# A change to a kernel

A Trainium2 kernel in raw Bass. Each change is traced through the code before it is run; then its result is given, and at the end why.

## The inputs

The reference program's inputs, by name, type and shape:

~~~text
x: float32 [64, 32, 512]
cond_128: float32 [64, 128]
fside_S_0: float32 [32]
L0_cond_W0: float32 [128, 128]
L0_cond_b0: float32 [128]
L0_cond_W1: float32 [128, 128]
L0_cond_b1: float32 [128]
L0_cond_W2: float32 [128, 8]
L0_cond_b2: float32 [8]
L0_cond_weight: float32 [8, 32, 32, 1]
L0_cond_bias_k: float32 [8, 32]
L0_attn_in_proj_w: float32 [10304, 512]
L0_attn_conv_weight: float32 [6144, 4]
L0_attn_conv_bias: float32 [6144]
L0_attn_dt_bias: float32 [64]
L0_attn_A_log: float32 [64]
L0_attn_D: float32 [64]
L0_attn_norm_weight: float32 [4096]
L0_attn_out_proj_w: float32 [512, 4096]
L0_cond2_weight: float32 [32, 8, 9]
L0_cond2_c_weight: float32 [32, 128]
L0_ffn_weight: float32 [512, 512]
L0_ffn_bias: float32 [512]
L0_ffn_centroids: float32 [64, 512]
L0_ffn_assignments: int32 [512]
~~~

## The kernel

This version passes the check below. Parts that the changes do not touch are left out, as marked.

~~~python
from contextlib import ExitStack
import concourse.bass as bass
from concourse import mybir
from concourse.alu_op_type import AluOpType as ALU
F32 = mybir.dt.float32
FR = mybir.dt.float32r
I32 = mybir.dt.int32
ACT = mybir.ActivationFunctionType
AX = mybir.AxisListType
NT = 16
NS = 32
XP = 520
# ... lines 13 to 19 stand in the diff
        self.items, self.book = [], book
    def wait(self, kind, key):
        self.items.append(("wait", kind, key))
    def op(self, fn, kind=None, key=None, step=1):
        if kind is not None:
            events = self.book.setdefault(kind, {})
            assert key not in events, (kind, key)
            events[key] = (len(events) + 1) * step
        self.items.append(("op", fn, kind, step))
    def emit(self, eng, sems):
        seen = {}
        for it in self.items:
            if it[0] == "wait":
                v = self.book[it[1]][it[2]]
                if seen.get(it[1], 0) < v:
                    eng.wait_ge(sems[it[1]], v)
                    seen[it[1]] = v
            else:
# ... lines 38 to 45 stand in the diff
            return ctx.enter_context(nc.sbuf_tensor(name, shape, dt))
        acc = sb("acc", [128, NT, XP])
        xh = sb("xh", [128, 4, 1024], FR)
        xl = sb("xl", [128, 4, 1024], FR)
        wh = sb("wh", [128, 10, 512], FR)
        wl = sb("wl", [128, 10, 512], FR)
        oh = sb("oh", [128, 4, 512], FR)
        ol = sb("ol", [128, 4, 512], FR)
        yh = sb("yh", [128, 2, 512], FR)
        yl = sb("yl", [128, 2, 512], FR)
        uf = sb("uf", [128, 128], FR)
        avh = yh[:, :, :].rearrange("p b t -> p (b t)")
        avl = yl[:, :, :].rearrange("p b t -> p (b t)")
        ah = sb("ah", [128, 8, 64], FR)
# ... lines 60 to 63 left out
        rw = sb("rw", [128, RW, 512])
        ro = sb("ro", [128, RO, 512])
        pb = sb("pb", [128, 2, 512])
        cb = sb("cb", [128, 2, 512])
        big = sb("big", [128, 9216])
        xs = big[:, 0:2048].rearrange("p (j t) -> p j t", j=4)
        gate = big[:, 2048:4096].rearrange("p (j t) -> p j t", j=4)
        xsd = big[:, 4096:6144].rearrange("p (j t) -> p j t", j=4)
# ... lines 72 to 74 left out
        dtx = sb("dtx", [128, 2, 512])
        Lt = sb("Lt", [128, 1024])
        gmt = sb("gmt", [128, 2, 128])
        y = sb("y", [128, 2, 512])
        yq = sb("yq", [128, 512])
        yg = sb("yg", [128, 512])
# ... lines 81 to 84 left out
        mh = sb("mh", [128, 2])
        C = sb("C", [128, C_END])
        P = sb("P", [128, P_END])
        AW = sb("AW", [128, NT, 32])
        agb = sb("agb", [64, 32])
        bd = sb("bd", [128, 128])
# ... lines 91 to 99 stand in the diff
        PS = ctx.enter_context(nc.psum_tensor("PS", [128, 8, 512], F32))
        PP, PT, PG, PY, PO = (0, 1), 2, 3, (4, 5), (6, 7)
        book = {}
        pe, act, dve, pool, sp = (Queue(book) for _ in range(5))
        ident = C[:, C_ID:C_ID + 128]
        f = lambda a: a.bitcast(F32)
        def bc(a, *shape):
            return a.to_broadcast(list(shape))
        sp.op(lambda e: e.dma_start(gin_t, gin), "ld_g", 0, 16)
        sp.op(lambda e: e.dma_start(C[:, :], cst), "ld_c", 0, 16)
        sp.op(lambda e: e.dma_start(P[:, :], prm), "ld_p", 0, 16)
        wb = pb[:, 0, 0:256].rearrange("p (o k) -> p o k", o=32)
        b2t, bkt = sm[:, 0:8], pb[0:8, 1, 0:32]
        sp.op(lambda e: e.dma_start(b2t, b2), "ld_b2", 0, 16)
# ... lines 114 to 119 stand in the diff
        def load_w(u, m):
            q = 10 * u + m
            if q >= RW:
                qq = q - RW
                sp.wait("w_lo", (qq // 10, qq % 10))
                sp.wait("w_hi", (qq // 10, qq % 10))
            sp.op(lambda e: e.dma_start(rw[:, q % RW, :], w_in[(10 * (u % 8) + m)]), f"ld_w{q % RW}", (u, m), 16)
        def load_o(u, j):
            q = 4 * u + j
            if q >= RO:
                qq = q - RO
# ... lines 131 to 145 stand in the diff
            if u >= 1:
                act.wait("proj", (2 * u - 1, m))
            act.op(lambda e: e.copy(wh[:, m, :], rw[:, q % RW, :]), "w_hi", (u, m))
        def split_w_lo(u, m):
            q = 10 * u + m
            pool.wait("w_hi", (u, m))
            pool.op(lambda e: e.tensor_tensor(wl[:, m, :], rw[:, q % RW, :], f(wh[:, m, :]), ALU.subtract), "w_lo", (u, m))
        def split_o_hi(u, j):
            q, c = 4 * u + j, P_NW + 4 * (u % 8) + j
            act.wait(f"ld_o{q % RO}", (u, j))
            if u >= 1:
                act.wait("O", (2 * u - 1, 3))
            act.op(lambda e: e.mul(oh[:, j, :], ro[:, q % RO, :], P[:, c:c + 1]), "o_hi", (u, j))
# ... lines 159 to 172 left out
        W0, W1, eT, W2 = gin_t[:, 0:128], gin_t[:, 128:256], gin_t[:, 256:320], gin_t[:, 320:328]
# ... lines 174 to 188 left out
        dve.op(lambda e: e.tensor_tensor(lg, PS[0:64, PT, 0:8], b2t, ALU.add), "sx", 0)
        dve.wait("sx", 0)
        dve.op(lambda e: e.tensor_reduce(nm1, lg, AX.X, ALU.max, negate=True), "sx", 1)
        act.wait("sx", 1)
# ... lines 193 to 195 left out
        dve.wait("sx", 2)
        dve.op(lambda e: e.tensor_scalar(att, eb, rc1, None, ALU.mult), "sx", 3)
        dve.wait("sx", 3)
# ... lines 199 to 202 left out
        pe.wait("sx", 4)
# ... lines 204 to 209 left out
        dve.op(lambda e: e.tensor_copy(big[:, 4096:4224], PS[:, PY[0], 0:128]), "mx", 0)
        dve.wait("mix", 1)
        dve.op(lambda e: e.tensor_copy(attT, PS[0:8, PY[1], 0:64]), "mx", 1)
        pe.wait("mx", 1)
        pe.op(lambda e: e.matmul(PS[0:64, PG, 64:96], attT, bkt, start=True, stop=True), "mix", 2)
        dve.wait("mix", 2)
        dve.op(lambda e: e.tensor_copy(agb[:, :], PS[0:64, PG, 64:96]), "mx", 2)
        dve.wait("ld_wb", 0)
        dve.wait("mx", 0)
        for c in range(4):
            tmp = big[:, 1024 * c:1024 * c + 1024].rearrange("p (t o k) -> p t o k", t=4, o=32)
            dve.op(lambda e, c=c, tmp=tmp: e.tensor_tensor(
                tmp, bc(attr[:, 4 * c:4 * c + 4, :].rearrange("p t (o k) -> p t o k", o=1), 128, 4, 32, 8),
# ... lines 223 to 228 stand in the diff
        act.op(lambda e: e.activation(s4[64:128, 1:2], s4[64:128, 0:1], ACT.Exp), "rate", 0)
        dve.wait("rate", 0)
        dve.wait("sc", 3)
        dve.op(lambda e: e.tensor_scalar(scol[64:128, 0:1], s4[64:128, 1:2], -1.0, None, ALU.mult), "al", 1)
        act.wait("ld_wd", 0)
        act.op(lambda e: e.copy(wdh[:, :], cb[:, 0, :]), "wd", 0)
        dve.wait("wd", 0)
        dve.op(lambda e: e.tensor_tensor(wdl[:, :], cb[:, 0, :], f(wdh[:, :]), ALU.subtract), "wdl", 0)
        def X_dve(T):
            if T >= 1:
                dve.wait("X", T - 1)
            dve.wait("aw", T // 4)
            dve.op(lambda e: e.tensor_tensor(
                bd[:, :].rearrange("p (b o) -> p b o", b=4), bc(AW[:, T:T + 1, :], 128, 4, 32),
                bc(C[:, C_B4:C_B4 + 4].rearrange("p (b o) -> p b o", o=1), 128, 4, 32), ALU.mult), "bd", T)
            dve.wait("mx", 2)
            dve.op(lambda e: e.tensor_tensor(
                ab[:, :].rearrange("p (b o) -> p b o", b=4), bc(agb[:, :].rearrange("p (u o) -> p u o", u=1), 64, 4, 32),
                bc(C[0:64, C_ID + 4 * T:C_ID + 4 * T + 4].rearrange("p (b o) -> p b o", o=1), 64, 4, 32), ALU.mult), "ab", T)
        def X_pe(T, free):
# ... lines 249 to 253 left out
            for k in range(4):
                pe.op(lambda e, k=k: e.matmul(PS[:, PT, 128 * k:128 * k + 128], acc[:, T, 4 + 128 * k:132 + 128 * k],
                                              bd[:, :], start=True, stop=False))
                fn = lambda e, k=k: e.matmul(PS[:, PT, 128 * k:128 * k + 128], C[0:64, C_ONE:C_ONE + 128], ab[:, :],
                                             start=False, stop=True)
                pe.op(fn, "X", T) if k == 3 else pe.op(fn)
        def X_split(T, dst_h=None):
            a = 128 * (T % 8)
            src = PS[:, PT, :].rearrange("p (k t) -> p k t", k=4)
            act.wait("X", T)
            act.op(lambda e: e.copy(xh[:, :, a:a + 128], src), "xh", T)
            dve.wait("xh", T)
            dve.op(lambda e: e.tensor_tensor(xl[:, :, a:a + 128], src, f(xh[:, :, a:a + 128]), ALU.subtract), "xl", T)
        def D_pe(b):
# ... lines 268 to 270 left out
            pe.wait("xl", 4 * b + 3)
            n = 0
            for k in range(4):
                for w, v in ((wdh, xh), (wdh, xl), (wdl, xh)):
                    fn = lambda e, k=k, w=w, v=v, n=n: e.matmul(PS[:, PT, :], w[:, 128 * k:128 * k + 128], v[:, k, a:a + 512],
                                                                start=(n == 0), stop=(n == 11))
                    pe.op(fn, "D", b) if n == 11 else pe.op(fn)
                    n += 1
        v0, v1, v2, v3 = y[:, 0, :], y[:, 1, :], yq[:, :], yg[:, :]
        def D_chain(b, n=None):
            st = [0]
            def step(fn):
                dve.op(fn, "dch", (b, st[0]))
# ... lines 284 to 289 stand in the diff
                act.wait("yl", (n - 1, 3))
                act.wait("ys1", (n - 1, 3))
            act.op(lambda e: e.activation(v0, PS[:, PT, :], ACT.Identity, bias=P[:, P_DTB:P_DTB + 1]), "dv", b)
            dve.wait("dv", b)
            step(lambda e: e.scalar_tensor_tensor(out=v1, in0=v0, scalar=-1.0, in1=v0, op0=ALU.mult, op1=ALU.min))
# ... lines 295 to 297 left out
            step(lambda e: e.tensor_scalar(v1, v2, 2.0, None, ALU.add))
            step(lambda e: e.reciprocal(v3, v1))
            step(lambda e: e.tensor_tensor(v1, v2, v3, ALU.mult))
            step(lambda e: e.tensor_tensor(v2, v1, v1, ALU.mult))
# ... lines 302 to 309 left out
        def DT_pe(b, free):
            pe.wait("dsp", b)
            pe.wait("dv", b)
            for w in free:
                pe.wait(*w)
            for i in range(4):
                fn = lambda e, i=i: e.transpose(PS[:, PO[0], 128 * i:128 * i + 128], v1[:, 128 * i:128 * i + 128], ident)
                pe.op(fn, "DT", b) if i == 3 else pe.op(fn)
        def DT_split(b):
            a = 4 * (b % 2)
            src = PS[:, PO[0], :].rearrange("p (i c) -> p i c", i=4)
            act.wait("DT", b)
            act.op(lambda e: e.copy(dtt[:, a:a + 4, :], src[:, :, 0:64]), "dtt", b)
            act.op(lambda e: e.copy(ah[:, a:a + 4, :], src[:, :, 64:128]), "ah", b)
            dve.wait("ah", b)
            dve.op(lambda e: e.tensor_tensor(al[:, a:a + 4, :], src[:, :, 64:128], f(ah[:, a:a + 4, :]), ALU.subtract), "alo", b)
# ... lines 326 to 328 left out
        def proj(n, m):
# ... lines 330 to 332 left out
            pe.wait("w_lo", (u, m))
            pe.wait("xl", 4 * (2 * half + tb) + 3)
            if q >= 2:
                pe.wait("ev", divmod(q - 2, 10))
            bank = PP[q % 2]
            i = 0
            for k in range(4):
                for w, v in ((wh, xh), (wh, xl), (wl, xh)):
                    fn = lambda e, k=k, w=w, v=v, i=i: e.matmul(PS[:, bank, :], w[:, m, 128 * k:128 * k + 128],
# ... lines 342 to 344 left out
        def evac(n, m):
            half, g, tb = who(n)
            q = 10 * n + m
            bank = PP[q % 2]
            act.wait("proj", (n, m))
            if m < 6:
                z = 6 * n + m
                if z >= 2:
                    act.wait("tap", (*divmod(z - 2, 6), 2))
                    act.wait("silu", divmod(z - 2, 6))
                c = 6 * g + m
                if z == 0:
                    act.wait("mx", 1)
# ... lines 358 to 364 left out
            else:
                if n >= 1:
                    act.wait("yg", (n - 1, 3))
                act.op(lambda e: e.activation(gate[:, m - 6, :], PS[:, bank, :], ACT.Silu), "ev", (n, m))
        def taps(n, m):
            half, g, tb = who(n)
            z, c = 6 * n + m, 6 * g + m
            cv = cb[:, z % 2, :].rearrange("p (s t) -> p s t", t=32)
# ... lines 373 to 381 left out
        def silu(n, m):
            z = 6 * n + m
            act.wait("tap", (n, m, 2))
            if m < 2:
                if n >= 1:
                    act.wait("G", (n - 1, 3))
                dst = (Bs, Cs)[m]
            else:
                if n >= 1:
                    act.wait("T", (n - 1, 3))
                    act.wait("xsd", (n - 1, 3))
                dst = xs[:, m - 2, :]
            act.op(lambda e: e.activation(dst, cb[:, z % 2, :], ACT.Silu), "silu", (n, m))
        def xsd_op(n, j):
            half, g, tb = who(n)
            act.wait("silu", (n, 2 + j))
# ... lines 398 to 401 left out
        def av(n):
# ... lines 403 to 405 left out
            pool.wait("ah", b)
            pool.wait("alo", b)
# ... lines 408 to 414 left out
        def seg(n):
# ... lines 416 to 418 left out
            if n == 0:
                pe.wait("alo", 0)
            for r in range(2):
                if n >= 1:
                    pe.wait("acc", (n - 1, 2 + r))
# ... lines 424 to 426 left out
        def expo(n):
            for r in range(2):
                act.wait("seg", (n, r))
                if n >= 1:
                    act.wait("M", (n - 1, 3))
                act.op(lambda e, r=r: e.activation(Lt[:, 512 * r:512 * r + 512], PS[:, PO[r], :], ACT.Exp), "L", (n, r))
        def A(n, i):
            z, a = 4 * n + i, 128 * i
            if i == 0 and n in block_at:
                pe.wait("dv", block_at[n])
            for m in range(6):
                pe.wait("silu", (n, m))
            if z >= 1:
                pe.wait("dtx", divmod(z - 1, 4))
            if z == 0:
                pe.wait("alo", 0)
            for j in range(4):
                fn = lambda e, j=j: e.transpose(PS[:, PT, 128 * j:128 * j + 128], xs[:, j, a:a + 128], ident)
                pe.op(fn, "T", (n, i)) if j == 3 else pe.op(fn)
            pe.wait(*shared[0])
            shared[0] = ("Gm", (n, i))
            pe.op(lambda e: e.matmul(PS[:, PG, 128 * (i % 2):128 * (i % 2) + 128], Bs[:, a:a + 128], Cs[:, a:a + 128],
                                     start=True, stop=True), "G", (n, i))
        def A_dve(n, i):
            half, g, tb = who(n)
            z, r = 4 * n + i, i % 2
            dve.wait("T", (n, i))
            dve.wait("dtt", 2 * half + tb)
            if z >= 2:
                dve.wait("Y", divmod(z - 2, 4))
            dve.op(lambda e: e.tensor_tensor(
                dtx[:, r, :].rearrange("p (h c) -> p h c", h=8), PS[:, PT, :].rearrange("p (h c) -> p h c", h=8),
                bc(dtt[:, 4 * tb + i, 8 * g:8 * g + 8].rearrange("p (h o) -> p h o", o=1), 128, 8, 64), ALU.mult), "dtx", (n, i))
            dve.wait("G", (n, i))
            if z >= 2:
                dve.wait("M", divmod(z - 2, 4))
            dve.op(lambda e: e.tensor_tensor(gmt[:, r, :], PS[:, PG, 128 * r:128 * r + 128], C[:, C_GM:C_GM + 128], ALU.mult),
                   "Gm", (n, i))
        def M_dve(n, i):
            r = i % 2
            if i >= 2 or n >= 1:
                dve.wait("Y", divmod(4 * n + i - 2, 4))
            dve.wait("L", (n, i // 2))
            dve.wait("Gm", (n, i))
            dve.op(lambda e: e.tensor_tensor(
                Mb[:, r], bc(Lt[:, 256 * i:256 * i + 256].rearrange("p (h o t) -> p h o t", h=8, o=1), 128, 8, 4, 32),
                bc(gmt[:, r, :].rearrange("p (o q t) -> p o q t", o=1, q=4), 128, 8, 4, 32), ALU.mult), "M", (n, i))
        def Y(n, i):
            z, r = 4 * n + i, i % 2
            pe.wait("M", (n, i))
            pe.wait("dtx", (n, i))
            if z >= 2:
                pe.wait("y", divmod(z - 2, 4))
            for h in range(8):
                c = 64 * (h % 2)
                fn = lambda e, h=h, c=c: e.matmul(PS[c:c + 64, PY[r], 128 * (h // 2):128 * (h // 2) + 128],
                                                  dtx[:, r, 64 * h:64 * h + 64], Mb[:, r, h], start=True, stop=True)
                pe.op(fn, "Y", (n, i)) if h == 7 else pe.op(fn)
        def y_dve(n, i):
            z, r, a = 4 * n + i, i % 2, 128 * i
            dve.wait("Y", (n, i))
            for j in range(4):
                dve.wait("xsd", (n, j))
# ... lines 490 to 493 left out
            if z >= 2:
                dve.wait("yq", divmod(z - 2, 4))
                dve.wait("yg", divmod(z - 2, 4))
# ... lines 497 to 507 left out
        def y_act(n, i):
# ... lines 509 to 515 left out
            act.wait("yg", (n, i))
# ... lines 517 to 520 left out
        def y_pool(n, i):
            z, r = 4 * n + i, i % 2
            pool.wait("yq", (n, i))
# ... lines 524 to 530 left out
            pool.wait("yh", (n, i))
# ... lines 532 to 546 left out
        def rstd_pool(n, i):
# ... lines 548 to 550 left out
            if z >= 4:
                pool.wait("acc", divmod(z - 4, 4))
            pool.op(lambda e: e.tensor_tensor(rs[:, i:i + 1], vr[:, i:i + 1], mh[:, 0:1], ALU.pow), "rs", (n, i))
        def O(n, i):
            z, r, u = 4 * n + i, i % 2, n // 2
            pe.wait("yh", (n, i))
# ... lines 557 to 560 left out
            if i == 0 and n in block_at:
                pe.wait("ah", block_at[n])
                pe.wait("alo", block_at[n])
            if z >= 2:
                pe.wait("acc", divmod(z - 2, 4))
            q = 0
            for j in range(4):
                for v, w in ((yh, oh), (yh, ol), (yl, oh)):
                    fn = lambda e, j=j, v=v, w=w, q=q: e.matmul(PS[:, PO[r], :], v[:, r, 128 * j:128 * j + 128], w[:, j, :],
                                                                start=(q == 0), stop=(q == 11))
                    pe.op(fn, "O", (n, i)) if q == 11 else pe.op(fn)
                    q += 1
        def add_out(n, i):
            half, g, tb = who(n)
            T, r = 8 * half + 4 * tb + i, i % 2
            dve.wait("O", (n, i))
            dve.wait("rs", (n, i))
            dve.wait("X", T)
            if n >= 2 and g >= 1:
# ... lines 580 to 604 stand in the diff
            real, prev = n < NS, n >= 1
# ... lines 606 to 622 stand in the diff
                        rstd_dve(n - 1, m - 2)
# ... lines 624 to 636 stand in the diff
                    if m < 6:
                        taps(n, m)
                    if 1 <= m <= 6:
                        silu(n, m - 1)
                    if m == 6:
                        xsd_op(n, 0)
# ... lines 643 to 654 stand in the diff
                    if m == 5:
                        D_pe(b)
                        D_chain(b, n)
                if prev:
                    if m <= 2:
                        Y(n - 1, m + 1)
# ... lines 661 to 663 left out
                if real:
# ... lines 665 to 667 left out
                    if m >= 7:
                        A(n, m - 7)
                    if m == 9:
                        Y(n, 0)
                        if b is not None:
                            DT_pe(b, [("L", (n, 0))])
# ... lines 674 to 791 stand in the diff
            r = T % 2
            banks = (PY, PO)[r]
            lgt = PS[:, banks[1], 224:288]
            nm, sx, rc = s4[:, 2 + r:3 + r], s4[:, 4 + r:5 + r], s4[:, 6 + r:7 + r]
            d = spots[T]
            dve.wait("ff", T)
            if T >= 1:
                dve.wait("fn", T - 1)
                dve.wait("q", T - 1)
            dve.op(lambda e: e.tensor_reduce(s4[:, 0:1], lgt, AX.X, ALU.max), "fm", T)
            dve.wait("fm", T)
            dve.op(lambda e: e.tensor_scalar(nm, s4[:, 0:1], -10.0, None, ALU.mult), "fn", T)
            act.wait("fn", T)
            if T >= 2:
                act.wait("pm", T - 2)
                act.wait("qm", T - 2)
# ... lines 808 to 822 stand in the diff
            dve.wait("pp", T)
            dve.wait("pm", T - 1)
            dve.op(lambda e: e.tensor_tensor(pmx[:, :], pmx[:, :], ex[:, r, :], ALU.max), "pm", T)
# ... lines 826 to 840 stand in the diff
        dve.op(lambda e: e.tensor_reduce(sm[:, 40:41], PS[0:64, PT, 0:128], AX.X, ALU.max), "cs", 0)
        dve.wait("cs", 0)
        dve.op(lambda e: e.tensor_scalar(csel, bc(sm[:, 40:41], 64, 128), 0.01, None, ALU.is_gt), "cs", 1)
        pe.wait("cs", 1)
# ... lines 845 to 870 stand in the diff
        block.sync(lambda e: sp.emit(e, sems))
        block.tensor(lambda e: pe.emit(e, sems))
        block.scalar(lambda e: act.emit(e, sems))
        block.vector(lambda e: dve.emit(e, sems))
        block.gpsimd(lambda e: pool.emit(e, sems))
def kernel(x, cond_128, fside_S_0, L0_cond_W0, L0_cond_b0, L0_cond_W1, L0_cond_b1, L0_cond_W2, L0_cond_b2,
           L0_cond_weight, L0_cond_bias_k, L0_attn_in_proj_w, L0_attn_conv_weight, L0_attn_conv_bias, L0_attn_dt_bias,
           L0_attn_A_log, L0_attn_D, L0_attn_norm_weight, L0_attn_out_proj_w, L0_cond2_weight, L0_cond2_c_weight,
           L0_ffn_weight, L0_ffn_bias, L0_ffn_centroids, L0_ffn_assignments):
    import numpy as np
    import concourse.bacc as bacc
    from concourse.bass_utils import run_bass_kernel_spmd
    A = np.asarray
    cat = np.concatenate
    xa = A(x).reshape(16, 128, 512)
    embT = A(cond_128).T
    gin = cat([A(L0_cond_W0), A(L0_cond_W1), embT, A(L0_cond_W2)], axis=1)
    b2 = np.tile(A(L0_cond_b2)[None, :], (64, 1))
    wbank = np.tile(A(L0_cond_weight)[..., 0].transpose(2, 1, 0).reshape(32, 256), (4, 1))
# ... lines 890 to 895 left out
    w_in = np.stack([lay(slice(r, r + 128)) for r in rows])
    w_dt = lay(np.concatenate([np.arange(10240, 10304)] * 2))
    w_out = A(L0_attn_out_proj_w).T.reshape(32, 128, 512)
    cw, cb = A(L0_attn_conv_weight), A(L0_attn_conv_bias)
    cc = []
    for g in range(8):
        cc += [4096 + 128 * g, 5120 + 128 * g] + [512 * g + 128 * j for j in range(4)]
    cwp = np.stack([cw[c:c + 128] for c in cc], axis=1).reshape(128, 192)
    cbp = np.stack([cb[c:c + 128] for c in cc], axis=1)
    Dp = np.repeat(A(L0_attn_D), 64).reshape(32, 128).T
# ... lines 906 to 912 stand in the diff
    same = seq[:, None] == seq[None, :]
    cst = np.zeros((128, C_END), np.float32)
# ... lines 915 to 921 stand in the diff
    cst[:, C_V:C_V + 32] = s[:, None] <= np.arange(32)[None, :]
    cst[:, C_B4:C_B4 + 4] = seq[:, None] == np.arange(4)[None, :]
# ... lines 924 to 937 stand in the diff
        a = np.ascontiguousarray(a)
# ... lines 939 to 944 stand in the diff
~~~

## The check

Each version is built for the chip and then run in the instruction-level simulator with its race detector on. The run must end, and the outputs must be finite and agree with the reference within bounds. A version can fail by a data race, a semaphore race, a deadlock, NaN or inf, wrong values, a read of memory that it has not written, or a refusal by the build. The simulator fills memory that was never written with NaN and refuses most reads of bytes that still belong to an earlier tile.

## Change 1, to the kernel above

~~~diff
--- before.py
+++ after.py
@@ -13,7 +13,7 @@
 RW = 3
 RO = 2
 C_ID, C_U, C_GM, C_WM, C_ONE, C_R, C_V, C_B4, C_T16, C_IOTA, C_END = 0, 128, 256, 384, 512, 640, 768, 800, 804, 820, 821
-P_CW, P_CB, P_D, P_NW, P_B0, P_B1, P_DTB, P_AL, P_END = 0, 192, 240, 272, 304, 305, 306, 307, 308
+P_CW, P_CB, P_D, P_NW, P_B0, P_B1, P_DTB, P_AL, P_FS, P_END = 0, 192, 240, 272, 304, 305, 306, 307, 308, 309
 GELU_IN = 128 + 128 + 64 + 8
 class Queue:
     def __init__(self, book, step=1):
@@ -38,8 +38,8 @@
                 ins = it[1](eng)
                 if it[2] is not None:
                     ins.then_inc(sems[it[2]], it[3])
-def adaln_attn_ffn_kernel(nc, x, emb, gin, b2, wbank, biask, w_in, w_dt, w_out, prm, cst, cw2, ctxw, cbias,
-                          w_ffn, b_ffn, asg, out):
+def adaln_attn_ffn_kernel(nc, x, emb, gin, b2, wbank, biask, w_in, w_dt, w_out, prm, cst, cw4, ctxw,
+                          w_ffn, b_ffn, asg, x2s, out):
     ctx = ExitStack()
     with ctx:
         def sb(name, shape, dt=F32):
@@ -91,9 +91,9 @@
         ab = sb("ab", [64, 128])
         sm = sb("sm", [64, 64])
         scol = sb("scol", [128, 2])
-        bB = ro[:, :, :].rearrange("p b t -> p (b t)")[:, 0:576]
-        gin_t = y[:, :, :].rearrange("p b t -> p (b t)")[:, 0:GELU_IN]
-        w2c = rw[:, :, :].rearrange("p b t -> p (b t)")[:, 0:1152].rearrange("p (k c) -> p k c", k=9)
+        gin_t = y[:, 0, 0:GELU_IN]
+        w4 = sb("w4", [128, 3, 32])
+        cxb = sb("cxb", [128, NT])
         s4 = sb("s4", [128, 8])
         pmx = sb("pmx", [128, 64])
         ex = sb("ex", [128, 2, 64])
@@ -114,6 +114,8 @@
         sp.op(lambda e: e.dma_start(pb[:, 0, 0:256], wbank), "ld_wb", 0, 16)
         sp.op(lambda e: e.dma_start(bkt, biask), "ld_bk", 0, 16)
         sp.op(lambda e: e.dma_start(cb[:, 0, :], w_dt), "ld_wd", 0, 16)
+        sp.op(lambda e: e.dma_start(y[:, 1, 0:96], cw4), "ld_c4", 0, 16)
+        sp.op(lambda e: e.dma_start(yq[:, 0:128], ctxw), "ld_cx", 0, 16)
         for c in range(4):
             sp.op(lambda e, c=c: e.dma_start(acc[:, 4 * c:4 * c + 4, 4:516], x[4 * c:4 * c + 4].rearrange("t p d -> p t d")),
                   f"ld_x{c}", 0, 16)
@@ -131,15 +133,6 @@
                 sp.wait("o_lo", (qq // 4, qq % 4))
                 sp.wait("o_hi", (qq // 4, qq % 4))
             sp.op(lambda e: e.dma_start(ro[:, q % RO, :], w_out[4 * (u % 8) + j]), f"ld_o{q % RO}", (u, j), 16)
-        for u in range(16):
-            if u == 0:
-                for m in range(10):
-                    load_w(0, m)
-            for j in range(4):
-                load_o(u, j)
-            if u < 15:
-                for m in range(10):
-                    load_w(u + 1, m)
         def split_w_hi(u, m):
             q = 10 * u + m
             act.wait(f"ld_w{q % RW}", (u, m))
@@ -223,6 +216,21 @@
                 bc(wb.rearrange("p (u o) k -> p u o k", u=1), 128, 4, 32, 8), ALU.mult), "mxa", c)
             dve.wait("mxa", c)
             dve.op(lambda e, c=c, tmp=tmp: e.tensor_reduce(AW[:, 4 * c:4 * c + 4, :], tmp, AX.X, ALU.add), "aw", c)
+        dve.wait("ld_c4", 0)
+        dve.op(lambda e: e.tensor_tensor(w4[:, :, :].rearrange("p q o -> p (q o)"), y[:, 1, 0:96], C[:, C_WM:C_WM + 96],
+                                         ALU.mult), "w4", 0)
+        pe.wait("ld_cx", 0)
+        pe.wait("mx", 0)
+        pe.op(lambda e: e.matmul(PS[:, PY[0], 128:192], yq[:, 0:128], eT, start=True, stop=True), "cx", 0)
+        cxt = yq[:, 128:192].rearrange("p (t b) -> p t b", b=4)
+        dve.wait("cx", 0)
+        dve.op(lambda e: e.tensor_tensor(cxt, PS[:, PY[0], 128:192].rearrange("p (t b) -> p t b", b=4),
+                                         bc(C[:, C_B4:C_B4 + 4].rearrange("p (o b) -> p o b", o=1), 128, 16, 4), ALU.mult),
+               "cxm", 0)
+        dve.wait("cxm", 0)
+        dve.op(lambda e: e.tensor_reduce(yq[:, 192:208], cxt, AX.X, ALU.add), "cxm", 1)
+        dve.wait("cxm", 1)
+        dve.op(lambda e: e.tensor_scalar(cxb[:, :], yq[:, 192:208], P[:, P_FS:P_FS + 1], None, ALU.add), "cxm", 2)
         dve.wait("ld_p", 0)
         dve.op(lambda e: e.tensor_scalar(s4[64:128, 0:1], P[64:128, P_AL:P_AL + 1], 80.0, None, ALU.min), "al", 0)
         act.wait("al", 0)
@@ -284,6 +292,10 @@
                 dve.wait("dch", (b, st[0]))
                 st[0] += 1
             act.wait("D", b)
+            if b == 0:
+                act.wait("cx", 0)
+                act.wait("cxm", 2)
+                act.wait("w4", 0)
             if b >= 1:
                 act.wait("DT", b - 1)
             if n is not None and n >= 1:
@@ -580,25 +592,20 @@
                 dve.wait("acc", (n - 2, i))
             dve.op(lambda e: e.scalar_tensor_tensor(out=acc[:, T, 4:516], in0=PS[:, PO[r], :], scalar=rs[:, i:i + 1],
                                                     in1=acc[:, T, 4:516], op0=ALU.mult, op1=ALU.add), "acc", (n, i))
-        for m in range(10):
-            split_w_hi(0, m)
-            split_w_lo(0, m)
         for T in range(4):
             X_dve(T)
             X_pe(T, [("mix", 2), ("xl", T - 1)] if T else [("sx", 0)])
             X_split(T)
         D_pe(0)
         D_chain(0)
-        DT_pe(0, [])
-        DT_split(0)
+        for m in range(10):
+            split_w_hi(0, m)
+            split_w_lo(0, m)
         block_at = {0: 1, 15: 2, 16: 3}
         def X_tile(T, n):
-            free = [("xl", T - 1)]
-            if n == 0:
-                free += [("alo", 0), ("ah", 0)]
-            else:
+            free = [("xl", T - 1), ("dv", (T - 1) // 4)] if T % 4 == 0 else [("xl", T - 1)]
+            if n >= 1:
                 free.append(("dtx", (n - 1, 3)))
-            X_dve(T)
             X_pe(T, free)
             X_split(T)
         def stage(n):
@@ -606,17 +613,11 @@
             b = block_at.get(n)
             for m in range(10 if real else 6):
                 if prev:
+                    if m <= 1:
+                        A_dve(n - 1, m + 2)
+                        M_dve(n - 1, m + 2)
                     if m <= 3:
                         y_dve(n - 1, m)
-                    if m == 0:
-                        A_dve(n - 1, 2)
-                        M_dve(n - 1, 1)
-                    if m == 1:
-                        A_dve(n - 1, 3)
-                        M_dve(n - 1, 2)
-                    if m == 2:
-                        M_dve(n - 1, 3)
-                    if m <= 3:
                         y_act(n - 1, m)
                         y_pool(n - 1, m)
                     if 2 <= m <= 5:
@@ -624,13 +625,16 @@
                         rstd_pool(n - 1, m - 2)
                         add_out(n - 1, m - 2)
                 if real:
-                    if m == 5:
+                    if m == (6 if n == 0 else 5):
                         av(n)
                     if m == 8:
                         A_dve(n, 0)
                     if m == 9:
                         A_dve(n, 1)
                         M_dve(n, 0)
+                        M_dve(n, 1)
+                if b is not None and 2 <= m <= 5:
+                    X_dve(4 * b + m - 2)
                 if real:
                     proj(n, m)
                     evac(n, m)
@@ -643,12 +647,16 @@
                         xsd_op(n, 1)
                     if m in (7, 8):
                         xsd_op(n, m - 5)
+                    if n % 2 == 0 and 5 <= m <= 8:
+                        split_o_hi(n // 2, m - 5)
                     if n % 2 == 0 and m >= 6:
-                        split_o_hi(n // 2, m - 6)
                         split_o_lo(n // 2, m - 6)
                     if n % 2 == 1 and n < NS - 1:
                         split_w_hi(n // 2 + 1, m)
                         split_w_lo(n // 2 + 1, m)
+                if n == 0 and m == 1:
+                    DT_pe(0, [])
+                    DT_split(0)
                 if b is not None:
                     if 2 <= m <= 5:
                         X_tile(4 * b + m - 2, n)
@@ -674,118 +682,140 @@
                             DT_split(b)
                 if prev and m == 0:
                     A(n - 1, 3)
-        for n in range(NS + 1):
-            stage(n)
+                if n == NS:
+                    if m == 4:
+                        one_hot()
+                    if m <= 3:
+                        weights2(m)
+                    if m >= 2:
+                        second(m - 2)
         end_n = NS - 1
-        cwr = big[:, 4608:5760]
-        sp.wait("y", (end_n, 3))
-        sp.wait("yg", (end_n, 3))
-        sp.wait("Y", (end_n, 3))
-        sp.op(lambda e: e.dma_start(cwr, cw2), "ld_cw", 0, 16)
-        fin = big[:, 0:96]
-        sp.op(lambda e: e.dma_start(fin, ctxw), "ld_cx", 0, 16)
-        cbt = big[0:64, 96:128]
-        sp.op(lambda e: e.dma_start(cbt, cbias), "ld_cb", 0, 16)
+        def last_acc(T):
+            return ("acc", (16 * (T // 8) + 14 + (T // 4) % 2, T % 4))
+        def store_x2(T):
+            sp.wait(*last_acc(T))
+            sp.wait("pad", 1)
+            sp.op(lambda e: e.dma_start(x2s[T], acc[:, T, :]), f"sx{T // 4}", T, 16)
+        def G_of(T):
+            w = (wh, wl)[(T % 4) // 2][:, :, :].rearrange("p a b -> p (a b)").bitcast(F32)
+            return w[:, 2068 * (T % 2):2068 * (T % 2) + 2068].rearrange("p (b c) -> p b c", b=4)
+        def load_G(T):
+            sp.wait(f"sx{T // 4}", 4 * (T // 4) + 3)
+            if T < 4:
+                sp.wait("proj", (end_n, 4 if T % 2 == 0 else 8))
+            else:
+                sp.wait("cv", T - 4)
+            for j in range(4):
+                src = bass.AP(x2s.tensor, T * 128 * XP + j, [[XP, 32], [32 * XP, 4], [1, 517]])
+                sp.op(lambda e, j=j, src=src: e.dma_start(G_of(T)[32 * j:32 * j + 32], src), f"ld_G{T % 4}", (T, j), 16)
+        xhf = xh[:, :, :].rearrange("p a b -> p (a b)")
+        xlf = xl[:, :, :].rearrange("p a b -> p (a b)")
+        fh = xhf[:, 0:2304].rearrange("p (k c) -> p k c", k=4)
+        fl = xlf[:, 0:2304].rearrange("p (k c) -> p k c", k=4)
+        rwf = rw[:, :, :].rearrange("p a b -> p (a b)")
+        rof = ro[:, :, :].rearrange("p a b -> p (a b)")
+        raws = (rwf[:, 0:576], rwf[:, 576:1152], rof[:, 0:576], rwf[:, 0:576])
+        bB = pb[:, :, :].rearrange("p a b -> p (a b)")[:, 0:576]
+        asi, asf, ohf = xs[0:64, 2, :].bitcast(I32), xs[0:64, 3, :], Lt[0:64, 0:512]
+        def x3_slot(f32r, T):
+            return f32r[:, 2304 + 512 * (T % 3):2816 + 512 * (T % 3)]
+        for u in range(16):
+            if u == 0:
+                for m in range(10):
+                    load_w(0, m)
+            for j in range(4):
+                load_o(u, j)
+            if u < 15:
+                for m in range(10):
+                    load_w(u + 1, m)
+            if u == 8:
+                for T in range(8):
+                    store_x2(T)
+        sp.wait("w_lo", (15, 9))
+        for k in (0, 1):
+            sp.op(lambda e, k=k: e.dma_start(raws[k], w_ffn[k]), f"ld_f{k}", 0, 16)
         sp.wait("o_lo", (15, 3))
+        sp.op(lambda e: e.dma_start(raws[2], w_ffn[2]), "ld_f2", 0, 16)
+        load_G(0)
+        load_G(2)
+        load_G(1)
+        load_G(3)
+        sp.wait("fl", 0)
+        sp.op(lambda e: e.dma_start(raws[3], w_ffn[3]), "ld_f3", 0, 16)
+        sp.wait("silu", (end_n, 5))
         sp.op(lambda e: e.dma_start(bB, b_ffn), "ld_bf", 0, 16)
-        asi = big[0:64, 512:1024].bitcast(I32)
+        sp.wait("T", (end_n, 3))
+        for j in range(4):
+            sp.wait("xsd", (end_n, j))
         sp.op(lambda e: e.dma_start(asi, asg), "ld_as", 0, 16)
-        raw = big[:, 5888:8192].rearrange("p (k c) -> p k c", k=4)
-        sp.op(lambda e: e.dma_start(raw, w_ffn), "ld_wf", 0, 16)
-        act.wait("ld_wf", 0)
-        act.wait("proj", (end_n, 9))
-        fh = wh[:, 0:5, :].rearrange("p a b -> p (a b)")[:, 0:2304].rearrange("p (k c) -> p k c", k=4)
-        fl = wl[:, 0:5, :].rearrange("p a b -> p (a b)")[:, 0:2304].rearrange("p (k c) -> p k c", k=4)
-        act.op(lambda e: e.copy(fh, raw), "fh", 0)
-        pool.wait("fh", 0)
-        pool.op(lambda e: e.tensor_tensor(fl, raw, f(fh), ALU.subtract), "fl", 0)
-        dve.wait("ld_cw", 0)
-        dve.wait("w_lo", (15, 9))
-        dve.op(lambda e: e.tensor_tensor(w2c, cwr.rearrange("p (k c) -> p k c", k=9),
-                                         bc(C[:, C_WM:C_WM + 128].rearrange("p (o c) -> p o c", o=1), 128, 9, 128),
-                                         ALU.mult), "w2c", 0)
-        pe.wait("ld_cx", 0)
-        pe.wait("alo", 3)
-        pe.wait("dtx", (end_n, 3))
-        pe.op(lambda e: e.matmul(PS[0:64, PT, 0:32], fin[:, 32:96], fin[:, 0:32], start=True, stop=True), "cx", 0)
-        dve.wait("cx", 0)
-        dve.wait("ld_cb", 0)
-        cx = sm[:, 0:32]
-        dve.op(lambda e: e.tensor_tensor(cx, PS[0:64, PT, 0:32], cbt, ALU.add), "cxs", 0)
-        cxr = (pb[:, 0, :], pb[:, 1, :], cb[:, 0, :], cb[:, 1, :])
-        bdx = big[0:64, 2048:4096]
-        dve.wait("cxs", 0)
-        dve.op(lambda e: e.tensor_tensor(
-            bdx.rearrange("p (b o) -> p b o", b=64), bc(cx.rearrange("p (u o) -> p u o", u=1), 64, 64, 32),
-            bc(C[0:64, C_ID:C_ID + 64].rearrange("p (b o) -> p b o", o=1), 64, 64, 32), ALU.mult), "bdx", 0)
-        pe.wait("bdx", 0)
-        for c in range(4):
-            if c >= 1:
-                pe.wait("cxr", c - 1)
-            pe.op(lambda e, c=c: e.matmul(PS[:, PT, :], C[0:64, C_ONE:C_ONE + 128], bdx[:, 512 * c:512 * c + 512],
-                                          start=True, stop=True), "cr", c)
-            act.wait("cr", c)
-            act.op(lambda e, c=c: e.copy(cxr[c], PS[:, PT, :]), "cxr", c)
-        ohf = Lt[0:64, 0:512]
-        asf = Lt[0:64, 512:1024]
-        dve.wait("ld_as", 0)
-        dve.op(lambda e: e.tensor_copy(asf, asi), "oh0", 0)
-        dve.wait("oh0", 0)
-        dve.op(lambda e: e.tensor_scalar(ohf, asf, C[0:64, C_IOTA:C_IOTA + 1], None, ALU.is_equal), "oh1", 0)
-        dve.op(lambda e: e.memset(pmx[:, :], 0.0), "pm", -1)
-        spots = [big[:, 512 * T:512 * T + 512] for T in range(NT)]
+        for T in range(8, 12):
+            store_x2(T)
+        def weights2(k):
+            act.wait(f"ld_f{k}", 0)
+            act.wait("proj", (end_n, 9))
+            act.op(lambda e: e.copy(fh[:, k, :], raws[k]), "fh", k)
+            pool.wait("fh", k)
+            pool.op(lambda e: e.tensor_tensor(fl[:, k, :], raws[k], f(fh[:, k, :]), ALU.subtract), "fl", k)
+        def one_hot():
+            dve.wait("ld_as", 0)
+            dve.op(lambda e: e.tensor_copy(asf, asi), "oh0", 0)
+            dve.wait("oh0", 0)
+            dve.wait("M", (end_n, 3))
+            dve.op(lambda e: e.tensor_scalar(ohf, asf, C[0:64, C_IOTA:C_IOTA + 1], None, ALU.is_equal), "oh1", 0)
+            dve.op(lambda e: e.memset(pmx[:, :], 0.0), "pm", -1)
+        spots = [big[:, 2048 + 512 * T:2560 + 512 * T] for T in range(14)] + [dtx[:, 0, :], dtx[:, 1, :]]
         qs = sb("qs", [128, NT])
-        x3 = y
         def conv2(T):
-            a, bank = 128 * (T % 8), PP[T % 2]
-            pe.wait("w2c", 0)
-            pe.wait("acc", (NS - 2 if (T // 4) % 2 == 0 else NS - 1, T % 4) if T >= 8 else (14 + (T // 4) % 2, T % 4))
-            pe.wait("pad", 1)
+            bank = PP[T % 2]
+            pe.wait(f"ld_G{T % 4}", (T, 3))
             if T >= 2:
                 pe.wait("x3", T - 2)
             else:
                 pe.wait("ev", (end_n, 8 + T))
+            G = G_of(T)
+            for q, off in enumerate((0, 4, 5)):
+                for b in range(4):
+                    fn = lambda e, q=q, b=b, off=off: e.matmul(PS[32 * b:32 * b + 32, bank, :], w4[:, q, :],
+                                                               G[:, b, off:off + 512], start=(q == 0), stop=(q == 2))
+                    pe.op(fn, "cv", T) if (q == 2 and b == 3) else pe.op(fn)
+        def x3_act(T):
+            act.wait("cv", T)
+            if T >= 2:
+                act.wait("xt", T - 2)
+            else:
+                act.wait("T", (end_n, 3))
+            act.op(lambda e: e.activation(xs[:, T % 2, :], PS[:, PP[T % 2], :], ACT.Identity, bias=cxb[:, T:T + 1]), "x3", T)
+        def turn(T):
+            pe.wait("x3", T)
+            if T >= 1:
+                pe.wait("x3l", T - 1)
+            else:
+                pe.wait("dtx", (end_n, 3))
             for k in range(4):
-                for d in range(9):
-                    fn = lambda e, k=k, d=d: e.matmul(PS[:, bank, 128 * k:128 * k + 128],
-                                                      acc[:, T, 128 * k + d:128 * k + d + 128], w2c[:, d, :],
-                                                      start=(d == 0), stop=(d == 8))
-                    pe.op(fn, "cv", T) if (k == 3 and d == 8) else pe.op(fn)
-        def x3_ops(T):
-            a, bank, r = 128 * (T % 8), PP[T % 2], T % 2
-            src = PS[:, bank, :].rearrange("p (k t) -> p k t", k=4)
-            x3v = x3[:, r, :].rearrange("p (k t) -> p k t", k=4)
-            dve.wait("cv", T)
-            dve.wait("cxr", 3)
-            if T < 2:
-                dve.wait("yq", (end_n, 3))
-            if T >= 2:
-                dve.wait("x3l", T - 2)
-            dve.op(lambda e: e.tensor_tensor(x3v, src, bc(cxr[T // 4][:, 128 * (T % 4):128 * (T % 4) + 128].rearrange("p (o t) -> p o t", o=1),
-                                                          128, 4, 128), ALU.add), "x3", T)
-            act.wait("x3", T)
-            if T >= 8:
-                act.wait("ff", T - 8)
-            act.op(lambda e: e.copy(xh[:, :, a:a + 128], x3v), "x3h", T)
-            pool.wait("x3h", T)
-            pool.op(lambda e: e.tensor_tensor(xl[:, :, a:a + 128], x3v, f(xh[:, :, a:a + 128]), ALU.subtract), "x3l", T)
+                fn = lambda e, k=k: e.transpose(PS[:, PT, 128 * k:128 * k + 128], xs[:, T % 2, 128 * k:128 * k + 128], ident)
+                pe.op(fn, "xt", T) if k == 3 else pe.op(fn)
+        def x3_split(T):
+            act.wait("xt", T)
+            if T >= 3:
+                act.wait("ff", T - 3)
+            act.op(lambda e: e.copy(x3_slot(xhf, T), PS[:, PT, :]), "x3h", T)
+            dve.wait("x3h", T)
+            dve.op(lambda e: e.tensor_tensor(x3_slot(xlf, T), PS[:, PT, :], f(x3_slot(xhf, T)), ALU.subtract), "x3l", T)
         def ffn(T):
-            a, r = 128 * (T % 8), T % 2
-            banks = (PY, PO)[r]
+            banks = (PY, PO)[T % 2]
             pe.wait("x3l", T)
-            pe.wait("fl", 0)
+            pe.wait("fl", 3)
             if T >= 2:
                 pe.wait("dn", (T - 2, 1))
-                pe.wait("se", T - 2)
             else:
                 pe.wait("y" if T == 0 else "acc", (end_n, 3))
             for c in range(2):
                 q = 0
                 for k in range(4):
-                    for v, w in ((xh, fh), (xh, fl), (xl, fh)):
-                        fn = lambda e, k=k, v=v, w=w, q=q, c=c: e.matmul(PS[:, banks[c], 0:288], v[:, k, a:a + 128],
-                                                                         w[:, k, 288 * c:288 * c + 288],
-                                                                         start=(q == 0), stop=(q == 11))
+                    for v, w in ((xhf, fh), (xhf, fl), (xlf, fh)):
+                        fn = lambda e, k=k, v=v, w=w, q=q, c=c: e.matmul(
+                            PS[:, banks[c], 0:288], x3_slot(v, T)[:, 128 * k:128 * k + 128],
+                            w[:, k, 288 * c:288 * c + 288], start=(q == 0), stop=(q == 11))
                         pe.op(fn, "ff", T) if (q == 11 and c == 1) else pe.op(fn)
                         q += 1
         def ffn_ops(T):
@@ -808,15 +838,11 @@
             act.op(lambda e: e.activation(ex[:, r, :], lgt, ACT.Exp, bias=nm, scale=10.0, accum_out=sx), "se", T)
             dve.wait("ld_bf", 0)
             if T == 0:
-                dve.wait("fl", 0)
-                dve.wait("cr", 3)
-                dve.wait("w2c", 0)
-                dve.wait("oh0", 0)
+                dve.wait("yh", (end_n, 3))
                 dve.wait("Y", (end_n, 3))
             dve.op(lambda e: e.tensor_tensor(d[:, 0:288], PS[:, banks[0], 0:288], bB[:, 0:288], ALU.add), "dn", (T, 0))
             dve.wait("se", T)
             dve.op(lambda e: e.tensor_tensor(d[:, 288:512], PS[:, banks[1], 0:224], bB[:, 288:512], ALU.add), "dn", (T, 1))
-            dve.wait("se", T)
             dve.op(lambda e: e.reciprocal(rc, sx), "frc", T)
             dve.wait("frc", T)
             dve.op(lambda e: e.tensor_scalar(ex[:, r, :], ex[:, r, :], rc, None, ALU.mult), "pp", T)
@@ -826,15 +852,30 @@
             dve.op(lambda e: e.tensor_reduce(s4[:, 1:2], ex[:, r, :], AX.X, ALU.max), "qm", T)
             dve.wait("qm", T)
             dve.op(lambda e: e.tensor_scalar(qs[:, T:T + 1], s4[:, 1:2], 0.01, None, ALU.is_gt), "q", T)
-        for T in range(NT + 1):
-            if T < NT:
-                conv2(T)
-                x3_ops(T)
-            if T >= 1:
-                ffn(T - 1)
-                ffn_ops(T - 1)
+            dve.wait("q", T)
+            dve.op(lambda e: e.scalar_tensor_tensor(out=d, in0=d, scalar=qs[:, T:T + 1], in1=acc[:, T, 4:516],
+                                                    op0=ALU.mult, op1=ALU.add), "res", T)
+        def second(step):
+            if step < NT:
+                conv2(step)
+                x3_act(step)
+            if 1 <= step <= NT:
+                turn(step - 1)
+                x3_split(step - 1)
+            if 2 <= step <= NT + 1:
+                ffn(step - 2)
+                ffn_ops(step - 2)
+            if step == 4:
+                for T in range(12, 16):
+                    store_x2(T)
+            if step + 4 < NT:
+                load_G(step + 4)
+        for n in range(NS + 1):
+            stage(n)
+        for step in range(4, NT + 2):
+            second(step)
         pe.wait("pm", NT - 1)
-        pe.wait("cxr", 3)
+        pe.wait("x3l", NT - 1)
         pe.op(lambda e: e.transpose(PS[0:64, PT, 0:128], pmx[:, :], ident), "pt", 0)
         dve.wait("pt", 0)
         csel = gmt[0:64, 0, 0:128]
@@ -845,26 +886,13 @@
         pe.wait("oh1", 0)
         pe.wait("var", (end_n, 3))
         pe.op(lambda e: e.matmul(PS[:, PG, :], csel, ohf, start=True, stop=True), "rsel", 0)
-        rowm = yg[:, :]
         dve.wait("rsel", 0)
-        dve.op(lambda e: e.tensor_copy(rowm, PS[:, PG, :]), "rm", 0)
-        dve.wait("rm", 0)
-        pool.wait("rm", 0)
-        pool.wait("dn", (NT - 1, 1))
         for T in range(NT):
-            d = spots[T]
-            eng, k = (pool, "mp") if T % 3 == 2 else (dve, "md")
-            if eng is dve:
-                dve.wait("dn", (T, 1))
-            eng.op(lambda e, d=d: e.tensor_tensor(d, d, rowm, ALU.mult), k, T)
-        for T in range(NT):
-            d = spots[T]
-            dve.wait("mp" if T % 3 == 2 else "md", T)
-            dve.wait("q", T)
-            dve.op(lambda e, d=d, T=T: e.scalar_tensor_tensor(out=d, in0=d, scalar=qs[:, T:T + 1], in1=acc[:, T, 4:516],
-                                                              op0=ALU.mult, op1=ALU.add), "res", T)
-            sp.wait("res", T)
-            sp.op(lambda e, d=d, T=T: e.dma_start(out[T], d), "st", T, 16)
+            dve.wait("res", T)
+            dve.wait(f"sx{T // 4}", 4 * (T // 4) + 3)
+            dve.op(lambda e, T=T: e.copy_predicated(acc[:, T, 4:516], PS[:, PG, :].bitcast(I32), spots[T]), "fin", T)
+            sp.wait("fin", T)
+            sp.op(lambda e, T=T: e.dma_start(out[T], acc[:, T, 4:516]), "st", T, 16)
         sp.wait("st", NT - 1)
         sems = {k: ctx.enter_context(nc.semaphore("s_" + k)) for k in book}
         block = ctx.enter_context(nc.Block())
@@ -906,7 +934,7 @@
     nw = A(L0_attn_norm_weight).reshape(32, 128).T
     dtb = np.tile(A(L0_attn_dt_bias), 2)[:, None]
     alog = np.tile(A(L0_attn_A_log), 2)[:, None]
-    prm = cat([cwp, cbp, Dp, nw, A(L0_cond_b0)[:, None], A(L0_cond_b1)[:, None], dtb, alog], axis=1)
+    prm = cat([cwp, cbp, Dp, nw, A(L0_cond_b0)[:, None], A(L0_cond_b1)[:, None], dtb, alog, np.tile(A(fside_S_0), 4)[:, None]], axis=1)
     p = np.arange(128)
     s = p % 32
     seq = p // 32
@@ -915,7 +943,8 @@
     cst[:, C_ID:C_ID + 128] = np.eye(128)
     cst[:, C_U:C_U + 128] = same & (p[:, None] > p[None, :])
     cst[:, C_GM:C_GM + 128] = same & (p[None, :] >= p[:, None])
-    cst[:, C_WM:C_WM + 128] = (p[:, None] // 8) == (p[None, :] // 8)
+    m4 = (s[:, None] // 8) == (np.arange(32)[None, :] // 8)
+    cst[:, C_WM:C_WM + 96] = cat([m4, m4, m4 & (seq[:, None] == 3)], axis=1)
     cst[:, C_ONE:C_ONE + 128] = 1.0
     b = np.arange(64)
     cst[:64, C_R:C_R + 128] = (b[:, None] % 4) == seq[None, :]
@@ -924,14 +953,14 @@
     cst[:64, C_T16:C_T16 + 16] = (b[:, None] // 4) == np.arange(16)[None, :]
     cst[:, C_IOTA] = p
     w2 = A(L0_cond2_weight)
-    cw2 = np.tile(np.tile(w2.transpose(1, 2, 0), (4, 1, 1)), (4, 1, 4)).reshape(128, 9 * 128)
-    ctxw = cat([A(L0_cond2_c_weight).T, embT], axis=1)
-    cbias = np.tile(A(fside_S_0)[None, :], (64, 1))
-    w_ffn = cat([A(L0_ffn_weight).T, A(L0_ffn_centroids).T], axis=1).reshape(4, 128, 576).transpose(1, 0, 2)
+    wt = np.tile(w2.transpose(1, 2, 0), (4, 1, 1))
+    cw4 = np.concatenate([np.stack([wt[:, j], wt[:, 4 + j], wt[:, 8]], axis=1) for j in range(4)]).reshape(128, 96)
+    ctxw = np.tile(A(L0_cond2_c_weight).T, (1, 4))
+    w_ffn = cat([A(L0_ffn_weight).T, A(L0_ffn_centroids).T], axis=1).reshape(4, 128, 576)
     b_ffn = np.tile(cat([A(L0_ffn_bias), np.zeros(64, np.float32)])[None, :], (128, 1))
     asg = np.tile(A(L0_ffn_assignments)[None, :], (64, 1))
     arrays = dict(x=xa, emb=embT, gin=gin, b2=b2, wbank=wbank, biask=A(L0_cond_bias_k), w_in=w_in, w_dt=w_dt, w_out=w_out,
-                  prm=prm, cst=cst, cw2=cw2, ctxw=ctxw, cbias=cbias, w_ffn=w_ffn, b_ffn=b_ffn, asg=asg)
+                  prm=prm, cst=cst, cw4=cw4, ctxw=ctxw, w_ffn=w_ffn, b_ffn=b_ffn, asg=asg)
     nc = bacc.Bacc("TRN2", target_bir_lowering=False, num_devices=1, dynamic_dma_scratch_size=1024)
     maps, args = {}, []
     for name, a in arrays.items():
@@ -939,6 +968,7 @@
         maps[f"in_{name}"] = a
         args.append(nc.dram_tensor(f"in_{name}", a.shape, mybir.dt.from_np(a.dtype), kind="ExternalInput").ap())
     o = nc.dram_tensor("out_x", (16, 128, 512), F32, kind="ExternalOutput").ap()
-    adaln_attn_ffn_kernel(nc, *args, o)
+    x2s = nc.dram_tensor("x2s", (16, 128, XP), F32, kind="Internal").ap()
+    adaln_attn_ffn_kernel(nc, *args, x2s, o)
     r = run_bass_kernel_spmd(nc, [maps], core_ids=[0])
     return r.results[0]["out_x"].reshape(64, 32, 512)
~~~

### Trace

1. Hunks in diff order.
 - Constants: `P_FS`, `P_END` 309. Signature: `cw4`, `x2s`.
 - `gin_t` now `y[:, 0, 0:328]`; new `w4` (384 B) and `cxb` (64 B).
 - New DMAs into `y[:, 1, 0:96]` and `yq[:, 0:128]`. The weight-load loop moves later in the text.
 - New `w4`, `cx`, `cxm` ops, with bank `PY[0]` columns 128:192. `D_chain(0)` gains three waits.
 - `split_w` moves after `D_chain(0)`; `DT_pe(0)` moves to stage 0, m=1; `X_tile` loses `X_dve` and gains `dv`.
 - `stage`: order of `A_dve`, `M_dve`, `X_dve`; `split_o_hi` moves to m=5..8; `second` overlaps stage 32.
 - Tail: `x2s` round trip, `G_of` in `wh`/`wl`, x3 slots in `xh`/`xl`, `raws`, `bB` in `pb`, new `spots`, `copy_predicated`. Host arrays follow.

2. New prologue. `y[:, 1, 0:96]` starts at flat column 512 and `gin_t` ends at 328, so they are disjoint. The `cx` matmul waits `ld_cx` and `mx` 0, the latter being the DVE copy out of `PY[0]` 0:128. DVE reads 128:192 after `cx`. `Y(0,0)`, the next printed writer of `PY[0]`, waits `M` (0,0), later on DVE than the waited `cxm` chain. `D_chain(0)` overwrites `y` and later `yq` only after `cx` 0, `cxm` 2 and `w4` 0. Whether lines 174-188 use `yq` is left out.

3. `cxm` 2 reads `P[:, P_FS:P_FS + 1]`, but `dve.wait("ld_p", 0)` stands after it. Is the load ordered otherwise? `P_B0` and `P_B1` are the biases of the conditioning layers whose logits reach `sx` 0. If the left-out activation waits for `ld_p`, DVE inherits that order through PE. The printed lines neither prove nor refute this; some doubt remains.

4. Values of `cxb`. `ctxw` is tiled four times, so partition 32j+o holds output o for all 64 sequences. The mask `C_B4` keeps b equal to the partition's sequence, and the reduce gives [128,16]. `fside` is tiled by 4. This equals the old `cbt` plus context term.

5. Convolution layout. `load_G` puts row 32b+s, shifted j, at partition 32j+s: offset `T*128*XP + j`, 517 columns, last column 3+516=519, inside 520. Offsets 0, 4, 5 with weights `wt[:, j]`, `wt[:, 4+j]`, `wt[:, 8]` give taps 0..3, 4..7, and j=3 at 5, which is 8. The third mask keeps only `seq == 3`. All nine taps appear once. The output row is 32b+o, where `cxb` fits as bias.

6. Four groups are open at once in one bank, each `PS[32 * b:32 * b + 32, bank, :]`. Does `start` at b=1 clear b=0? The Trainium skill's PSUM page states that the cleared zone is the bank times the quadrants written, so groups in different quadrants are independent. Start partitions 0/32/64/96 are legal column tiles, and one 512-wide fp32 row is one bank.

7. `G_of` bytes. T=0 and 2 cover columns 0:2068, blocks m=0..4; T=1 and 3 cover 2068:4136, blocks 4..8. `load_G` waits `proj` (31,4) or (31,8). PE completes in order, so those reads are over. Reloading T+4 waits `cv` T. Each `ld_G` semaphore takes four DMAs per tile and is awaited at the full count (T,3).

8. The `x2s` store. `store_x2(0)` waits `acc` (14,0); T=7 waits (15,3); T=8 (30,0); T=15 (31,3). `pad` 1 covers the border columns. `load_G` waits the fourth store of its group, count 64, so no partial count is used. On SP the early stores follow `load_w(9, m)`, whose last wait is `w_lo` (9,6) in stage 17, after stage 16 finished `acc` (15,3). Nothing circular appears.

9. SP tail against stage 32. `ld_f0`/`ld_f1` wait `w_lo` (15,9), `ld_f2` waits `o_lo` (15,3); then G 0,2,1,3 need only `proj` 31. `ld_f3` waits `fl` 0, produced by `weights2(0)` at m=0, while its user runs at m=3. `bB` waits `silu` (31,5), so `pb` is free. `ld_as` waits `T` (31,3), issued by PE at m=0; DVE needs it at m=4. This order unwinds.

10. `fh` fills `xh` columns 0:2304 after `proj` (31,9); x3 slots span 2304:3840 of 4096. Slot reuse at T=3 waits `ff` 0. The low parts follow `fh` or `x3h`. `turn(0)` waits `dtx` (31,3), later turns wait `x3l` T-1, so bank `PT` is read out first. `xs` slots wait `xt` T-2.

11. `ffn(0)` waits `y` (31,3) for `PY`; `ffn(1)` waits `acc` (31,3) for `PO`, placed at DVE m=5 before `ffn_ops(1)`. Dropping `se` T-2 is covered because `dn` (T-2,1) follows `dve.wait("se", T)`. Spots run from 2048 to 9216 exactly, plus both `dtx` halves. `yh` (31,3) covers `gate` readers and `Y` (31,3) covers matmul operands. `one_hot` precedes `second(2)` at m=4, so `pm` -1 is registered first.

12. Does the earlier `split_o_hi` deadlock at n=16? ACT at m=5 waits `O` (15,3) before `X_split(15)`, and PE's `D_pe(3)` needs `xl` 15. A deadlock needs `O` (15,3) after `D_pe(3)`; its call is left out. But `add_out` (15,3) sits on DVE at m=5 ahead of the `xl` 15 op and waits the same `O`, in unchanged lines of a version that ran. So `O` (15,3) precedes `D_pe(3)`, and the new wait resolves.

13. DVE reorder. At m=0, `A_dve(n-1,2)` needs `Y` (n-1,0), issued at m=9 of the previous stage. At m=1, `A_dve(n-1,3)` and `M_dve(n-1,3)` need `T` (n-1,3) and `Y` (n-1,1), both on PE at m=0; that `Y` waits `y` (n-2,3) from stage n-1. `M_dve(n,1)` at m=9 has its `Gm` just before. `X_dve(T)` waits `X` T-1 from the preceding m, or for T=4, 8 and 12 from the earlier block. For T=4, `dv` 0 replaces the old cover of `PT`; T=8 and 12 take `dv` 1 and 2.

14. Moved `DT_pe(0)`: PE reaches it after `proj(0,1)`, and `A(0,0)` and `seg(0)` wait `alo` 0. `av(0)` moves to m=6, behind `DT_split(0)`. PE uses `w4` without its own wait, but ACT waits `w4` 0 before `dv` 0 and PE waits `dv` 0.

15. Ending. `res` waits `q`, later than `dn` on a queue the Trainium skill's PSUM page calls strict FIFO. `fin` overwrites `acc` after `res` and the full store count. `copy_predicated` has one PSUM input, the int32 mask; 1.0 is non-zero and 0.0 zero, so it selects `d*q+acc` as before. `rsel` waits `var` (31,3). Growth in SBUF is 452 bytes; the total cannot be formed.

16. No printed line yields a fault. The riskiest new access is the `G` load over live `wh`/`wl` bytes, closed by `sp.wait("proj", (end_n, 4 if T % 2 == 0 else 8))`. Residual risk is `cxm` 2 before `ld_p` and unseen prologue buffers. The forecast is a pass.

Verdict before the run: it passes the check (chance of passing: 77 in 100).

### Result

The version passed the check.

## Why change 1 passed

A near version deadlocked:

~~~text
DeadlockException: Deadlock detected!
simulate(): machine quiescent with 8 timeline(s) still parked — deadlock:
  Core 0: DVE waits for SP, SP waits for DVE.
  Core 0: DVE is stuck at I-18900 (TensorCopy, kernel.py:758): s_ld_as (Sem161) is 0 and must be >= 16. SP I-793 (DMACopy, kernel.py:749) would add 16, but comes 28 instructions after I-753, where SP is stuck.
  Core 0: SP is stuck at I-753 (DMACopy, kernel.py:697): s_acc (Sem195) is 124 and must be >= 125. DVE I-18932 (TensorScalarPtr, kernel.py:593) would add 1, but comes 19 instructions after I-18900, where DVE is stuck; 3 more instructions would add to it.
[cut]
~~~

From that version to this one:

~~~diff
--- before.py
+++ after.py
@@ -684,9 +684,10 @@
                     A(n - 1, 3)
                 if n == NS:
-                    if m == 0:
+                    if m == 4:
                         one_hot()
                     if m <= 3:
                         weights2(m)
-                    second(m)
+                    if m >= 2:
+                        second(m - 2)
         end_n = NS - 1
         def last_acc(T):
@@ -728,7 +729,7 @@
                 for m in range(10):
                     load_w(u + 1, m)
-            if u in (8, 15):
-                for i in range(8):
-                    store_x2(8 * (u // 9) + i)
+            if u == 8:
+                for T in range(8):
+                    store_x2(T)
         sp.wait("w_lo", (15, 9))
         for k in (0, 1):
@@ -748,4 +749,6 @@
             sp.wait("xsd", (end_n, j))
         sp.op(lambda e: e.dma_start(asi, asg), "ld_as", 0, 16)
+        for T in range(8, 12):
+            store_x2(T)
         def weights2(k):
             act.wait(f"ld_f{k}", 0)
@@ -863,9 +866,12 @@
                 ffn(step - 2)
                 ffn_ops(step - 2)
+            if step == 4:
+                for T in range(12, 16):
+                    store_x2(T)
             if step + 4 < NT:
                 load_G(step + 4)
         for n in range(NS + 1):
             stage(n)
-        for step in range(6, NT + 2):
+        for step in range(4, NT + 2):
             second(step)
         pe.wait("pm", NT - 1)
~~~

The easiest place to break was SP's single ordered list against DVE's in stage 32. `store_x2(12)` waits `acc` (31,0), value 4·31+0+1 = 125. DVE produces it in `add_out` at m=2, and `acc` (31,3) only at m=5.

The near version queued stores 8 to 15 at `u in (8, 15)`, ahead of `ld_as`, and called `one_hot()` at m=0, ahead of all four of those adds. The message shows both halves. SP is stuck with `s_acc` at 124, needing 125. DVE is stuck on `s_ld_as`, with the `acc` add 19 instructions later and three more behind it.

Here the tail queues `ld_as` first, then `for T in range(8, 12): store_x2(T)`, which needs only `acc` (30,i), done in stage 31. Stores 12 to 15 wait until `if step == 4:`, behind `ld_as` on SP. So nothing ahead of `ld_as` needs a DVE op after `one_hot()`.

Moving `one_hot()` to m=4 alone would not do: `acc` (31,3) still follows it at m=5 (not run). The rule comes from the code and the message: each queue is emitted in text order, and a wait blocks everything behind it. The pass covers this schedule in the simulator only.

On a chip. No chip run of this version is shown, and a pass in the simulator leaves that open.

The trace in hindsight. The forecast was right. Steps 8 and 9 decided it: they give the `acc` keys of the stores and place `ld_as` before DVE's need at m=4. Neither places stores 12 to 15 behind `ld_as`, the ordering that the near version lacked, and step 16 names the `G` load as riskiest instead.

Step 9 is false in "need only `proj` 31": each `load_G` of T=0..3 also waits `sx0` at key 3, count 64.

The result settles step 3's doubt for the simulator: `cxm` 2 met no unordered read of `P`. Steps 2, 3 and 12 leaned on left-out lines, and step 12 argued from the unchanged `add_out` instead.

To carry over. When loads and stores share one DMA-issuing queue, list for each load a compute engine waits on every wait ahead of it in that queue, and check that none needs an instruction that engine issues after its own wait.
